# A change to a kernel

A Trainium2 kernel in raw Bass. Each change is traced through the code before it is run; then its result is given, and at the end why.

## The inputs

The reference program's inputs, by name, type and shape:

~~~text
L0_attn_x: float32 [2, 1024, 128]
L0_attn_W_q: float32 [128, 128]
L0_attn_W_k: float32 [128, 128]
L0_attn_W_v: float32 [128, 128]
L0_attn_W_o: float32 [128, 128]
L0_ffn_ln_gamma: float32 [128]
L0_ffn_ln_beta: float32 [128]
L0_ffn_fc1_q: int32 [128, 512]
L0_ffn_fc1_scales: float32 [1, 512]
L0_ffn_fc1_bias: float32 [512]
L0_ffn_fc2_q: int32 [512, 128]
L0_ffn_fc2_scales: float32 [4, 128]
L0_ffn_fc2_bias: float32 [128]
L1_attn_ln_gamma: float32 [128]
L1_attn_ln_beta: float32 [128]
L1_attn_Wq: float32 [128, 128]
L1_attn_bq: float32 [128]
L1_attn_Wk: float32 [128, 128]
L1_attn_bk: float32 [128]
L1_attn_Wv: float32 [128, 128]
L1_attn_bv: float32 [128]
L1_attn_Wo: float32 [128, 128]
L1_attn_bo: float32 [128]
L1_attn_mu: float32 [1, 1, 1, 1]
L1_ffn_w_gate: int32 [384, 128]
L1_ffn_w_up: int32 [384, 128]
L1_ffn_w_down: int32 [128, 384]
L2_attn_norm1_g: float32 [128]
L2_attn_norm1_b: float32 [128]
L2_attn_qkv_w: float32 [384, 128]
L2_attn_proj_w: float32 [128, 128]
L2_attn_proj_b: float32 [128]
L2_attn_norm2_g: float32 [128]
L2_attn_norm2_b: float32 [128]
L2_attn_fc1_w: float32 [512, 128]
L2_attn_fc1_b: float32 [512]
L2_attn_fc2_w: float32 [128, 512]
L2_attn_fc2_b: float32 [128]
L2_ffn_gate_w: float32 [16, 128]
L2_ffn_gate_bias: float32 [16]
L2_ffn_gate_proj: float32 [16, 176, 128]
L2_ffn_up_proj: float32 [16, 176, 128]
L2_ffn_down_proj: float32 [16, 128, 176]
L2_ffn_shared_gate_w: float32 [352, 128]
L2_ffn_shared_up_w: float32 [352, 128]
L2_ffn_shared_down_w: float32 [128, 352]
L3_attn_Wq: float32 [128, 128]
L3_attn_bq: float32 [128]
L3_attn_Wk: float32 [128, 128]
L3_attn_bk: float32 [128]
L3_attn_Wv: float32 [128, 128]
L3_attn_bv: float32 [128]
L3_attn_Wo: float32 [128, 128]
L3_attn_bo: float32 [128]
L3_ffn_Wr: float32 [128, 8]
L3_ffn_br: float32 [8]
L3_ffn_W1: float32 [8, 128, 512]
L3_ffn_b1: float32 [8, 512]
L3_ffn_W2: float32 [8, 512, 128]
L3_ffn_b2: float32 [8, 128]
~~~

## The kernel

This version passes the check below. Parts that the changes do not touch are left out, as marked.

~~~python
import concourse.bass as bass
from concourse import mybir
from contextlib import ExitStack
F32 = mybir.dt.float32
BF16 = mybir.dt.bfloat16
F32R = mybir.dt.float32r
I32 = mybir.dt.int32
ALU = mybir.AluOpType
ACT = mybir.ActivationFunctionType
AX = mybir.AxisListType
P = 128
D = 128
B = 2
S = 1024
TOK = B * S
NT = TOK // P
CH = 512
NC = TOK // CH
TPC = CH // P
# ... lines 20 to 24 left out
QH = S // CH
# ... lines 26 to 40 left out
NARENA = 32768
# ... lines 42 to 46 left out
RW = dict(fc2b=0, bv1=128, bo1=256, pb2=384, fc2b2=512, bkv3=640, bo3=896)
NROWS = 1024
WM = dict(q0=0, qs0=1, k0=2, ks0=3, v0=4, o0=5, q1=6, k1=7, v1=8, o1=9, q2=10, kv2=11, p2=13,
          q3=14, kv3=15, o3=17)
NW = 18
def sandwich(nc, x, w, cols, rows, rope, fc1q, fc2q, s2row, l1int, l2fc, r2w, r2b, moe2, moe2sel,
             r3w, r3b, moe3a, moe3b, consts, out):
    ctx = ExitStack()
    with ctx:
# ... lines 56 to 60 left out
        XH = sb("XH", [P, TOK])
        XN = sb("XN", [P, TOK])
        with nc.sbuf_tensor("SHARED", [P, NARENA + TOK], F32) as shared:
            pass
        ROUNDED = [(a, b, sb(f"ROUNDED{a}", [P, b - a], F32R)) for a, b in zip(PIECES, PIECES[1:])]
        ARENA, hT = shared[:, 0:NARENA], shared[:, NARENA:NARENA + TOK]
# ... lines 67 to 81 left out
        W = sb("W", [P, NW, D])
# ... lines 83 to 92 left out
        NMX, NBX = sb("NMX", [P, NT]), sb("NBX", [P, NT])
# ... lines 94 to 97 left out
        def bank(i, a=0, b=CH):
            return PS[:, i * CH + a:i * CH + b]
# ... lines 100 to 106 left out
        def chunk(buf, c):
            if isinstance(c, int):
                return buf[:, c * CH:(c + 1) * CH]
            return buf[:, bass.ds(c * CH, CH)]
# ... lines 111 to 142 left out
        v_own = sem("v_own")
# ... lines 144 to 147 left out
        k_root, pw_own = sem("k_root"), sem("pw_own")
        xn_ready = sem("xn_ready")
        xt_ready = sem("xt_ready")
        h_ready = sem("h_ready")
# ... lines 152 to 154 left out
        class Own:
# ... lines 156 to 160 left out
            def wait(self):
                self.eng.wait_ge(self.s, self.n)
            def link(self, ins):
                self.mark(ins)
                self.wait()
        class Edge:
            def __init__(self, name, slot=None, y=None, y_at=(4, 5, 6, 7), t_at=(0, 1, 0, 1), add=None,
                         inner=False, turn=True, eps2=None, keep=False, scale=1.0, bias=None, split=False,
# ... lines 169 to 171 left out
                self.scale, self.bias, self.split, self.pool_apply = scale, bias, split, pool_apply
# ... lines 173 to 175 left out
            def count(self, c, counted):
                return sum(counted(edges[n]) for n, k in ORDER[:ORDER.index((self.name, c)) + 1])
            def n_y(self, c):
                return self.count(c, lambda e: e.norm_y)
            def n_x(self, c):
                return self.count(c, lambda e: e.turn)
            def n_keep(self, c):
                return self.count(c, lambda e: e.keep)
            def n_scale(self, c):
                return self.count(c, lambda e: e.turn and not e.pool_apply)
# ... lines 186 to 201 left out
            for t in tiles(c):
                ins = dve.bn_aggr(mv[:, t, :], st[:, t * 6:t * 6 + 6])
            return ins
        def dve_y(dve, own, e, c):
            e.wait_y(dve, c)
            if e.add is not None:
                own.wait()
                own.link(dve.scalar_tensor_tensor(out=chunk(XH, c), in0=bank(e.y_at[c]), scalar=e.add,
                                                  in1=chunk(XH, c), op0=ALU.mult, op1=ALU.add))
            dve_stats(dve, own, STY, MVY[:, e.slot], e.y_tile, c).then_inc(y_var, 1)
        def dve_x(dve, own, e, c):
            if e.norm_y:
                dve.wait_ge(y_root, e.n_y(c))
                for t in tiles(c):
                    ins = dve.scalar_tensor_tensor(out=tile(X, t), in0=e.y_tile(t), scalar=RSY[:, e.slot, t:t + 1],
                                                   in1=tile(X, t), op0=ALU.mult, op1=ALU.add)
                ins.then_inc(x_sum, 1)
# ... lines 219 to 224 stand in the diff
            if e.turn:
                dve_stats(dve, own, STX, MVX, lambda t: tile(e.stream(), t), c).then_inc(x_var, 1)
        def dve_keep(dve, own, e, c):
            dve.wait_ge(k_root, e.n_keep(NC - 1) // NC)
            for t in tiles(c):
                ins = dve.tensor_scalar(tile(XH, t), tile(X, t), MVX[:, t, 0:1], RSK[:, t:t + 1],
                                        ALU.subtract, ALU.mult)
            own.mark(ins)
        def dve_shift(dve, own, c):
            own.link(dve.tensor_tensor(SHP[:, :, :], MVY[:, :, four(c), 0].rearrange("p e t -> p t e"),
                                       RSY[:, :, four(c)].rearrange("p e t -> p t e"), ALU.mult))
            own.link(dve.tensor_reduce(out=SHT[:, four(c)], in_=SHP[:, :, :], axis=AX.X, op=ALU.add))
            x3 = chunk(X, c).rearrange("p (t d) -> p t d", d=D)
            dve.tensor_tensor(x3, x3, SHT[:, four(c)].unsqueeze(2).broadcast_to([P, TPC, D]), ALU.subtract)\
               .then_inc(x_done, 1)
        def dve_edge(dve, own, e, before=lambda c: None):
            for s in range(NC + 1):
# ... lines 242 to 245 left out
                if 0 <= s - 1 < NC:
                    dve_x(dve, own, e, s - 1)
            for c in range(NC if e.keep else 0):
                dve_keep(dve, own, e, c)
        def pool_y(own, e, c):
            pool, k = own.eng, four(c)
            pool.wait_ge(y_var, e.n_y(c))
            own.link(pool.tensor_scalar(VEY[:, k], MVY[:, e.slot, k, 1], 1.0, EPS, ALU.mult, ALU.add))
            pool.tensor_tensor(RSY[:, e.slot, k], VEY[:, k], ROOT[:, k], ALU.pow).then_inc(y_root, 1)
        def pool_x(own, e, c):
            pool, k = own.eng, four(c)
            a, b = (1.0, EPS) if e.eps2 is None else (1.0 + EPS2[e.eps2], EPS * EPS2[e.eps2])
            pool.wait_ge(x_var, e.n_x(c))
            own.mark(pool.tensor_scalar(NMX[:, k], MVX[:, k, 0], -1.0, None, ALU.mult))
            own.link(pool.tensor_scalar(VEX[:, k], MVX[:, k, 1], a, b, ALU.mult, ALU.add))
            own.link(pool.tensor_tensor(RSX[:, k], VEX[:, k], ROOT[:, k], ALU.pow))
            if e.pool_apply:
                for t in tiles(c):
                    ins = pool.tensor_scalar(tile(XN, t), tile(e.stream(), t), NMX[:, t:t + 1], RSX[:, t:t + 1],
                                             ALU.add, ALU.mult)
                ins.then_inc(xn_ready, 1)
            else:
                pool.tensor_tensor(NBX[:, k], NMX[:, k], RSX[:, k], ALU.mult).then_inc(x_scale, 1)
# ... lines 269 to 272 left out
        def pool_edge(own, e):
            for s in range(NC + 1):
                if e.norm_y and s < NC:
                    pool_y(own, e, s)
                if 0 <= s - 1 < NC:
                    pool_x(own, e, s - 1)
            if e.keep:
                pool_keep(own)
        def act_apply(act, e, c):
            act.wait_ge(x_scale, e.n_scale(c))
            for t in tiles(c):
                ins = act.activation(tile(XN, t), tile(e.stream(), t), ACT.Identity, scale=RSX[:, t:t + 1],
                                     bias=NBX[:, t:t + 1])
            ins.then_inc(xn_ready, 1)
        def act_turned(act, e, c):
            act.wait_ge(xt_ready, e.n_x(c))
            src = bank(e.t_at[c])
            if e.split:
                act.activation(chunk(XH, c), src, ACT.Copy)
                ins = act.activation(chunk(hR, c), src, ACT.Copy)
            elif e.bias is None:
                ins = act.activation(chunk(hT, c), src, ACT.Copy)
            else:
                ins = act.activation(chunk(hT, c), src, ACT.Identity, scale=e.scale, bias=e.bias)
            ins.then_inc(h_ready, 1)
# ... lines 298 to 310 left out
        def pe_turn_x(pe, e, c):
            pe.wait_ge(xn_ready, e.n_x(c))
            for t in tiles(c):
                ins = pe.transpose(bank(e.t_at[c], t % TPC * D, t % TPC * D + D), tile(XN, t), ident[:, :])
            ins.then_inc(xt_ready, 1)
        def pe_edge(pe, e, then=lambda c: None):
            for c in range(NC):
                pe_turn_x(pe, e, c)
# ... lines 319 to 321 left out
        A = {}
        def sems(L, names):
            for nm in names.split():
                A[L, nm] = sem(f"L{L}_{nm}")
        COMMON = "proj qf rope part0 res part1 part2 vt vall q_wr ld0 ld1 vg o_sb aT aTs "
# ... lines 327 to 357 left out
        def pe_values(pe, L, c, vbias):
            if vbias is not None:
                pe_bias(pe, bank(4 + c), vbias, D)
            for t in tiles(c):
                dst = PS[:, 4 * CH + t * D:4 * CH + (t + 1) * D]
                ins = pe.matmul(dst, tile(hT, t), W[:, WM[f"v{L}"], :], start=vbias is None,
# ... lines 364 to 378 left out
        def pe_qkv0(pe):
            pe_turn_x(pe, edges[0], 0)
            pe_turn_x(pe, edges[0], 1)
            pe.wait_ge(w_in, 16)
            for c in range(NC):
                if c == 0:
                    pe.wait_ge(h_ready, 1)
                elif c == 1:
                    pe_turn_x(pe, edges[0], 2)
                    pe_turn_x(pe, edges[0], 3)
                    pe.wait_ge(h_ready, NC)
                else:
                    pe.wait_ge(A[0, "qf"], 2 * (c - 1))
                for m, name in enumerate(("q0", "qs0", "k0", "ks0")):
                    ins = pe.matmul(qkv0_bank(c, m), W[:, WM[name], :], chunk(hT, c), start=True, stop=True)
# ... lines 394 to 423 left out
        def pe_qkv1(pe, e):
            for c in range(NC):
                pe_turn_x(pe, e, c)
                pe.wait_ge(h_ready, e.n_x(c))
                pe_values(pe, 1, c, RW["bv1"])
                if c:
                    pe.wait_ge(A[1, "qf"], 2 * c)
                pe.matmul(bank(2), W[:, WM["q1"], :], chunk(hT, c), start=True, stop=True)
                pe.matmul(bank(3), W[:, WM["k1"], :], chunk(hT, c), start=True, stop=True)\
                  .then_inc(A[1, "proj"], 1)
        def act_qkv1(act, c):
# ... lines 435 to 438 left out
            for m in range(2):
                act.activation(QF[m], bank(2 + m), ACT.Identity, bias=col(("bq1", "bk1")[m]))\
# ... lines 441 to 490 left out
        def pe_attention_end(pe, L, out_w, bias):
# ... lines 492 to 501 left out
            for c in range(NC):
                pe.wait_ge(A[L, "aTs"], c + 1)
                for t in tiles(c):
                    pe_y(pe, t, [(tile(hT, t), W[:, WM[out_w], :])], bias)
                if c + 2 < NC:
                    turn(c + 2)
        def pe_y(pe, t, pairs, bias, at=4 * CH, ready=None):
            dst = PS[:, at + t * D:at + (t + 1) * D]
            if bias is not None and t % TPC == 0:
                pe_bias(pe, PS[:, at + t * D:at + t * D + CH], bias, D)
            for n, (a, b) in enumerate(pairs):
                ins = pe.matmul(dst, a, b, start=bias is None and n == 0,
                                stop=n == len(pairs) - 1 and (bias is None or t % TPC == TPC - 1))
            if t % TPC == TPC - 1:
                ins.then_inc(ready or y_ready, 1)
        def act_attention_end(act, L):
            for c in range(NC):
                act.wait_ge(A[L, "aT"], c + 1)
                act.activation(chunk(hT, c), bank(c % 2), ACT.Copy).then_inc(A[L, "aTs"], 1)
# ... lines 521 to 911 left out
        HID4 = [arena(23552 + 2048 * i, 2048).rearrange("p (m n) -> p m n", n=CH) for i in range(2)]
        LI = arena(0, 1152).bitcast(I32)
        LF = arena(1152, 1152)
        L2A = arena(22720, 512)
        L2B = arena(32256, 512)
# ... lines 917 to 943 left out
        def late(eng, upto):
            for part in range(upto + 1):
                eng.wait_ge(late_in[part], 16 * N_LATE[part])
        def sp_late(sp):
            sp.wait_ge(A[1, "pv"], QH * KT * NG)
            for part, loads in enumerate((
                    ((LI, l1int),),
                    ((L2A, l2fc[:, 0:512]), (L2B, l2fc[:, 512:1024]), (arena(3328, 48), r2w), (arena(3376, H + D), r2b)),
# ... lines 952 to 954 left out
            late(sp, 2)
            last = R2 * (NC - 1)
            for part, e0, e1 in ((3, 0, 2), (4, 2, 4), (5, 4, E3)):
                k = slice(e0 * F3, e1 * F3)
                sp.wait_ge(A[5, "gm"], last + min(R2, SHARED5 - (-e1 * F3 // P)))
                if part == 5:
                    sp.wait_ge(A[5, "um"], N5)
                sp.dma_start(M3A[:, k], moe3a[:, k]).then_inc(late_in[part], 16)
                sp.wait_ge(A[5, "um"], last + min(R2, SHARED5 - (-(18880 - 17984 + e1 * F3) // P)))
                if part == 4:
                    sp.wait_ge(A[5, "um"], N5)
                    sp.dma_start(SEL3, r3w.bitcast(BF16)).then_inc(late_in[part], 16)
                sp.dma_start(M3B[:, k], moe3b[:, k]).then_inc(late_in[part], 16)
            for part in (3, 4, 5):
                sp.wait_ge(late_in[part], 16 * N_LATE[part])
        YB = {n: NC * n for n in range(9)}
        def ffn_sems(n):
            for nm in ("f_w", "f_mm", "f_act"):
# ... lines 973 to 996 stand in the diff
            for m in range(4):
                act.wait_ge(A[n, "f_mm"], 4 * c + m + 1)
                act.activation(hid[c % 2][:, m, :], bank(2 + m % 2), func, bias=bias(m),
                               scale=scale(m) if scale else 1.0).then_inc(A[n, "f_act"], 1)
        def dve_dequant0(dve):
            dve.wait_ge(f0_in, 48)
            dve.tensor_scalar(FW1, FQ1, 128.0, None, ALU.subtract)
            dve.scalar_tensor_tensor(out=FW2, in0=FQ2, scalar=128.0, in1=FS2, op0=ALU.subtract,
                                     op1=ALU.mult).then_inc(A[1, "f_w"], 1)
        for nm in ("w", "mm", "sg", "mul"):
            A[3, nm] = sem(f"S3_{nm}")
        M3 = 3
        HID3 = [work(1536 * i, 1536).rearrange("p (m n) -> p m n", n=CH) for i in range(2)]
        SG3 = [work(3072 + 512 * i, 512) for i in range(2)]
        def pe_glu(pe, e):
            def down(c):
                pe.wait_ge(A[3, "mul"], M3 * c + M3)
                for i in range(TPC):
                    pe_y(pe, TPC * c + i, [(HID3[c % 2][:, m, i * P:i * P + P],
                                            LF[:, 768 + m * D:768 + m * D + D]) for m in range(M3)], None)
            for c in range(NC):
                pe_turn_x(pe, e, c)
                if c == 0:
                    pe.wait_ge(A[3, "w"], 1)
                pe.wait_ge(h_ready, e.n_x(c))
                for m in range(M3):
# ... lines 1023 to 1025 left out
                    pe.matmul(bank(2), LF[:, m * P:m * P + P], chunk(hT, c), start=True, stop=True)\
# ... lines 1027 to 1029 left out
                    pe.matmul(bank(3), LF[:, 384 + m * P:384 + m * P + P], chunk(hT, c),
                              start=True, stop=True).then_inc(A[3, "mm"], 1)
                if c:
                    down(c - 1)
            down(NC - 1)
# ... lines 1035 to 1044 left out
                dve.wait_ge(A[3, "mm"], 2 * n + 2)
                if m == 0 and c >= 2:
                    dve.wait_ge(y_ready, YB[3] + c - 1)
                dve.tensor_tensor(HID3[c % 2][:, m, :], SG3[n % 2], bank(3), ALU.mult)\
                   .then_inc(A[3, "mul"], 1)
        NJ = 3 * NC
        T1 = [work(512 * i, 512) for i in range(2)]
        T2 = [work(1024 + 512 * i, 512) for i in range(2)]
        QFT = work(2048, TOK)
        KF = work(4096, TOK)
        VF = work(6144, NT * 130).rearrange("p (t e) -> p t e", e=130)
        KVB = [work(8224 + 144 * i, 144) for i in range(2)]
        RD = work(8512, 32)
        for nm in ("mm", "exp", "feat", "kv", "kvb", "l_mm", "o", "aT", "aTs", "pj"):
            A[4, nm] = sem(f"S4_{nm}")
        for nm in ("mm", "exp", "vf", "feat", "kv", "kvb", "aT", "aTs"):
            A[6, nm] = sem(f"S6_{nm}")
        def job_bank(c, i):
# ... lines 1063 to 1069 stand in the diff
                if c == 0:
# ... lines 1071 to 1077 stand in the diff
                    for k in range(2 if i else 0):
                        t = TPC * c + 2 * (i - 1) + k
                        ins = pe.matmul(job_bank(c, i)[:, k * 256:k * 256 + 256], tile(hT, t),
                                        W[:, WM["kv2"]:WM["kv2"] + 2, :].rearrange("p a b -> p (a b)"),
                                        start=True, stop=True)
                    ins.then_inc(A[4, "mm"], 1)
            def kv(b):
                pe.wait_ge(A[4, "feat"], 3 * QH * (b + 1))
                for k in range(KT):
                    t = b * KT + k
                    ins = pe.matmul(bank(4 + 2 * b, 0, D + 1), tile(KF, t), VF[:, t, 0:D + 1],
                                    start=k == 0, stop=k == KT - 1)
                ins.then_inc(A[4, "kv"], 1)
# ... lines 1091 to 1097 stand in the diff
                                        KVB[c // QH], start=True, stop=True)
                    ins.then_inc(A[4, "l_mm"], 1)
            def turn(c):
                pe.wait_ge(A[4, "o"], 2 * c + 2)
                for t in tiles(c):
                    ins = pe.transpose(bank(c % 2, t % TPC * D, t % TPC * D + D), tile(XN, t), ident[:, :])
                ins.then_inc(A[4, "aT"], 1)
            def project(c):
# ... lines 1106 to 1129 stand in the diff
                src, t1 = job_bank(c, i), T1[j % 2]
                act.wait_ge(A[4, "mm"], j + 1)
                if i:
                    t = TPC * c + 2 * (i - 1)
                    act.activation(VF[:, t:t + 2, 0:D], pair_view(src, 1), ACT.Copy)
                    src, t1 = pair_view(src, 0), pair_view(t1, 0)
                if j >= 2:
                    act.wait_ge(A[4, "feat"], j - 1)
                act.activation(t1, src, ACT.Exp).then_inc(A[4, "exp"], 1)
        def dve_linear(dve, own, c):
            for i in range(3):
                j = 3 * c + i
                src, t1, t2 = job_bank(c, i), T1[j % 2], T2[j % 2]
                dst = chunk(QFT, c)
                if i:
                    at = c * CH + (i - 1) * 256
                    dst = KF[:, at:at + 256].rearrange("p (t e) -> p t e", t=2)
                    src, t1, t2 = pair_view(src, 0), pair_view(t1, 0), pair_view(t2, 0)
                dve.wait_ge(A[4, "exp"], j + 1)
# ... lines 1149 to 1156 stand in the diff
            dve.tensor_scalar(KVB[b][:, D:D + H], HEADM, bank(4 + 2 * b, D, D + 1), None, ALU.mult)\
               .then_inc(A[4, "kvb"], 1)
        def act_linear_norm(act):
            for c in range(NC):
                act.wait_ge(A[4, "aT"], c + 1)
                act.activation(chunk(hT, c), bank(c % 2), ACT.Copy).then_inc(A[4, "aTs"], 1)
        def dve_linear_norm(dve, own, c):
            r = RD.rearrange("p (t h) -> p t h", t=2)
            for i in range(2 * c, 2 * c + 2):
                dve.wait_ge(A[4, "l_mm"], i + 1)
                v = bank(2 + i % 2).rearrange("p (t e) -> p t e", t=2)
                if i:
                    dve.wait_ge(A[4, "o"], i)
                own.link(dve.tensor_scalar(r, v[:, :, D:D + H], 1e-6, None, ALU.add))
                own.link(dve.reciprocal(r, r))
                dve.tensor_tensor(XN[:, i * 256:i * 256 + 256].rearrange("p (t h d) -> p t h d", t=2, h=H),
                                  v[:, :, 0:D].rearrange("p t (h d) -> p t h d", h=H),
# ... lines 1174 to 1183 left out
        def pe_lin_features(pe, c, part):
            if part == 0:
                pe.wait_ge(h_ready, edges[6].n_x(c))
                if c:
                    pe.wait_ge(A[6, "vf"], 2 * c)
                pe.matmul(bank(6), W[:, WM["q3"], :], chunk(hT, c), start=True, stop=True).then_inc(A[6, "mm"], 1)
            else:
                pe.wait_ge(A[6, "exp"], 3 * c + 1)
            kv = W[:, WM["kv3"]:WM["kv3"] + 2, :].rearrange("p a b -> p (a b)")
            pe_bias(pe, bank(7 - part), RW["bkv3"], 2 * D)
            for k in range(2):
                t = TPC * c + 2 * part + k
                ins = pe.matmul(bank(7 - part, k * 256, k * 256 + 256), tile(hT, t), kv, start=False, stop=k == 1)
            ins.then_inc(A[6, "mm"], 1)
        def act_lin_features(act, c, part):
            if part == 0:
                act.wait_ge(A[6, "mm"], 3 * c + 1)
                if c:
                    act.wait_ge(A[6, "feat"], 3 * c)
                act.activation(TA6[0], bank(6), ACT.Exp, bias=col("bq3"))
                act.activation(TA6[1], bank(6), ACT.Relu, bias=col("bq3")).then_inc(A[6, "exp"], 1)
# ... lines 1205 to 1207 left out
            if part:
                act.wait_ge(A[6, "feat"], 3 * c + 1)
            act.activation(t1, src[:, :, 0:D], ACT.Exp)
            act.activation(t2, src[:, :, 0:D], ACT.Relu).then_inc(A[6, "exp"], 1)
            if c == 2 and part == 0:
                act.wait_ge(A[6, "kv"], 1)
            t = TPC * c % KT + 2 * part
            act.activation(VF6[:, t:t + 2, :], src[:, :, D:2 * D], ACT.Copy).then_inc(A[6, "vf"], 1)
        def dve_lin_features(dve, c, part):
            b = c % QH
            if part == 0:
# ... lines 1219 to 1221 left out
                dve.scalar_tensor_tensor(out=QF6[:, b * CH:b * CH + CH], in0=TA6[0], scalar=1.0, in1=TA6[1],
                                         op0=ALU.min, op1=ALU.add).then_inc(A[6, "feat"], 1)
# ... lines 1224 to 1226 left out
            dve.scalar_tensor_tensor(out=KF6[:, at:at + 256], in0=t1, scalar=1.0, in1=t2,
                                     op0=ALU.min, op1=ALU.add).then_inc(A[6, "feat"], 1)
        def pe_lin_kv(pe, b):
            pe.wait_ge(A[6, "feat"], 6 * b + 6)
# ... lines 1231 to 1233 left out
            ins.then_inc(A[6, "kv"], 1)
        def dve_lin_kv(dve, b):
            dve.wait_ge(A[6, "kv"], b + 1)
# ... lines 1237 to 1245 left out
        def pe_lin_proj(pe, b):
            for c in range(QH * b, QH * b + QH):
                pe.wait_ge(A[6, "aTs"], c + 1)
                for t in tiles(c):
                    pe_y(pe, t, [(tile(hT, t), W[:, WM["o3"], :])], RW["bo3"], at=(6 + c % QH - c) * CH)
        def act_lin_out(act, b):
            for c in range(QH * b, QH * b + QH):
                act.wait_ge(A[6, "aT"], c + 1)
                act.activation(chunk(hT, c), bank(6 + c % QH), ACT.Copy).then_inc(A[6, "aTs"], 1)
        def dve_top_k(dve, own, vals, e, k, sel, best, tmp, nt=NT):
# ... lines 1256 to 1280 left out
        for n in (5, 7):
            for nm in ("lg", "sc", "sc2", "cw", "cwT", "cwTs") if n == 7 else ("lg", "sc", "cw", "cwT", "cwTs"):
                A[n, nm] = sem(f"S{n}_{nm}")
# ... lines 1284 to 1288 left out
        def pe_logits(pe, c):
            pe.wait_ge(h_ready, edges[5].n_x(c))
# ... lines 1291 to 1309 left out
        def dve_clear5(dve, own):
# ... lines 1311 to 1314 left out
            own.wait()
# ... lines 1316 to 1357 left out
        def dve_route5_c(dve, own, b):
            own.wait()
# ... lines 1360 to 1370 left out
        def dve_route5_d(dve, own, b):
            own.wait()
# ... lines 1373 to 1377 left out
        for nm in ("htl", "w", "w_own", "gm", "um", "sg", "t", "p", "hi", "h", "dm", "ot"):
            A[5, nm] = sem(f"S5_{nm}")
        HL5 = [work_rounded(512 * i, 512) for i in range(2)]
        TM5 = [work(1024 + 512 * i, 512) for i in range(2)]
        HD5 = [work_rounded(2048 + 512 * i, 512) for i in range(2)]
        OT5 = work(3072, TOK)
        spare = KS_ALL[:, :, :, :].rearrange("p a b n -> p (a b n)").bitcast(F32)
        PR5 = [spare[:, CH * i:CH * i + CH] for i in range(2)]
        SG5 = [spare[:, CH * (2 + i):CH * (3 + i)] for i in range(2)]
        for nm in ("htl", "w", "w_own"):
            A[7, nm] = sem(f"S7_{nm}")
        def pool_split_weights(pool, stage, n, raw, hi, rest):
            pool.tensor_copy(hi, raw).then_inc(A[stage, "w_own"], 1)
            pool.wait_ge(A[stage, "w_own"], n + 1)
            pool.tensor_tensor(rest, raw, hi.bitcast(F32), ALU.subtract).then_inc(A[stage, "w"], 1)
        RP = 5
        ORDER5 = [22, 23, 24] + list(range(22))
# ... lines 1395 to 1401 stand in the diff
            return (R2 - SHARED5) * c + max(0, r - SHARED5)
        def pool_split5(pool, m, k):
            raw, hi, rest = dict(g=(MG, MGH, MGL), u=(MU, MUH, MUL), d=(MD, MDH, MDL))[m]
            at = slice(k * RP * P, (k + 1) * RP * P)
            pool_split_weights(pool, 5, W5[m, k], raw[:, at], hi[:, at], rest[:, at])
        def pe_split5(pe, c, r, names):
            k = ORDER5[r] // RP
            if c == 0 and (r == 0 or ORDER5[r - 1] // RP != k):
                pe.wait_ge(A[5, "w"], max(W5[m, k] for m in names) + 1)
        def pool_rest_of_h(pool, n, c):
            pool.wait_ge(h_ready, edges[n].n_x(c))
            pool.tensor_tensor(chunk(HTL[n], c), chunk(XH, c), chunk(hR, c).bitcast(F32), ALU.subtract)\
                .then_inc(A[n, "htl"], 1)
        def pe_parts(pe, dst, w, x, start, stop):
            pe.matmul(dst, w[0], x[0], start=start, stop=False)
            pe.matmul(dst, w[0], x[1], start=False, stop=False)
            return pe.matmul(dst, w[1], x[0], start=False, stop=stop)
# ... lines 1419 to 1424 left out
        def pe_moe5(pe):
            def down(i):
                c, r = divmod(i, R2)
                pe.wait_ge(A[5, "h"], i + 1)
                pe_split5(pe, c, r, "d")
                if r == 0 and c:
                    pe.wait_ge(A[5, "ot"], c)
                k = slice(ORDER5[r] * D, ORDER5[r] * D + D)
                pe_parts(pe, bank(5), (MDH[:, k], MDL[:, k]), (HD5[i % 2], HL5[i % 2]),
                         r == 0, r == R2 - 1).then_inc(A[5, "dm"], 1)
            for i in range(N5):
                c, r = divmod(i, R2)
                x = (chunk(hR, c), chunk(HTL[5], c))
# ... lines 1438 to 1447 left out
                if r >= SHARED5:
# ... lines 1449 to 1452 left out
                    ins = pe.matmul(bank(4), SEL2[:, k], chunk(CWT, c), start=True, stop=True)
                ins.then_inc(A[5, "um"], 1)
                if i >= 2:
                    down(i - 2)
                pe_beside_moe5(pe, c, r)
            down(N5 - 2)
            down(N5 - 1)
        def pe_beside_moe5(pe, c, r):
# ... lines 1461 to 1464 left out
            if c and r == (9 if c == 3 else 4):
                if c == 3:
                    pe.wait_ge(A[7, "lgs"], 2)
                elif c == 2:
                    pe.wait_ge(A[6, "vf"], 2)
                pe_turn_y(pe, edges[6], c - 1, OT5, A[5, "ot"], c)
            if c and r == (17 if c == 3 else 9):
                pe_turn_x(pe, edges[6], c - 1)
# ... lines 1473 to 1482 left out
            if c == 3 and r == 4:
                pe_turn_x(pe, edges[7], 0)
            if c == 3 and r == 5:
                pe_turn_x(pe, edges[7], 1)
# ... lines 1487 to 1492 left out
        def act_moe5(act):
# ... lines 1494 to 1498 left out
            def out(c):
                act.wait_ge(A[5, "dm"], R2 * c + R2)
                act.activation(chunk(OT5, c), bank(5), ACT.Copy).then_inc(A[5, "ot"], 1)
            for i in range(N5):
# ... lines 1503 to 1506 left out
                elif i >= 2:
# ... lines 1508 to 1563 left out
        def dve_beside_moe5(dve, own, c, r):
# ... lines 1565 to 1574 left out
            if c and r == (12 if c == 3 else 6):
                dve_x(dve, own, edges[6], c - 1)
# ... lines 1577 to 1585 left out
            if c == 3 and r == 0:
                dve_x(dve, own, edges[7], 0)
            if c == 3 and r == 1:
                dve_x(dve, own, edges[7], 1)
# ... lines 1590 to 1598 left out
        def pool_from_moe5(pool, pw):
            pool_y(pw, edges[6], 0)
            pool_x(pw, edges[6], 0)
            pool_y(pw, edges[6], 1)
            pool_x(pw, edges[6], 1)
            for c in range(2):
                pool_y(pw, edges[7], c)
            for c in range(2):
                pool_x(pw, edges[7], c)
            pool_y(pw, edges[6], 2)
            pool_x(pw, edges[6], 2)
# ... lines 1610 to 1614 left out
            pool_y(pw, edges[6], 3)
            pool_x(pw, edges[6], 3)
# ... lines 1617 to 1622 left out
            for c in range(2, 4):
                pool_y(pw, edges[7], c)
            for c in range(2, 4):
                pool_x(pw, edges[7], c)
            for c in range(2, 4):
                pool_rest_of_h(pool, 7, c)
            for c in range(NC):
                pool_y(pw, edges["end"], c)
# ... lines 1631 to 1634 left out
        for nm in ("hm", "ge", "hi", "lo", "w2", "wr", "ye", "ca", "cb", "cc", "acc", "lgs"):
# ... lines 1636 to 1652 left out
        def pe_logits7(pe, c):
            pe.wait_ge(h_ready, edges[7].n_x(c))
# ... lines 1655 to 1700 left out
        def pe_moe7(pe):
            pe.wait_ge(A[7, "cwTs"], 1)
            pe_turn_y(pe, edges[6], 3, OT5, A[5, "ot"], NC)
            def second(i):
# ... lines 1705 to 1713 left out
                pe_parts(pe, bank(3 + n % 2), (M3BH[:, at], M3BL[:, at]), (HG7[i % RING7], HL7[i % RING7]),
                         k == 0, k == 3).then_inc(A[7, "w2"], 1)
            def spread(n):
# ... lines 1717 to 1723 left out
                pe.matmul(bank(5), SEL3[:, e * P:e * P + P], chunk(CWT, c), start=True, stop=True)\
                  .then_inc(A[7, "wr"], 1)
            for i in range(N7 + 8):
                c, m = divmod(i, M7)
                if i < N7:
# ... lines 1729 to 1735 left out
                    pe_parts(pe, bank(i % 3), (M3AH[:, at], M3AL[:, at]), (chunk(hR, c), chunk(HTL[7], c)),
# ... lines 1737 to 1743 left out
        def pe_beside_moe7(pe, c, m):
# ... lines 1745 to 1748 left out
            if c == 0 and m == 10:
                pe.wait_ge(A[6, "vf"], 5)
                pe_turn_x(pe, edges[6], 3)
# ... lines 1752 to 1761 left out
            if c == 1 and m == 9:
                pe_turn_x(pe, edges[7], 2)
            if c == 1 and m == 10:
                pe_turn_x(pe, edges[7], 3)
# ... lines 1766 to 1778 left out
        def act_moe7(act):
            for i in range(N7 + 5):
                c, m = divmod(i, M7)
                if i < N7:
# ... lines 1783 to 1785 left out
                    act.activation(GE7[i % RING7], bank(i % 3), ACT.Gelu, bias=col("eb1", m)).then_inc(A[7, "ge"], 1)
                if 1 <= i < N7 + 1:
                    n = i - 1
                    act.wait_ge(A[7, "ge"], n + 1)
                    if n >= RING7:
                        act.wait_ge(A[7, "w2"], n - RING7 + 1)
                    act.activation(HG7[n % RING7], GE7[n % RING7], ACT.Copy).then_inc(A[7, "hi"], 1)
                if i % 4 == 0 and 8 <= i:
                    n = (i - 8) // 4
                    act.wait_ge(A[7, "w2"], 4 * n + 4)
                    if n >= 2:
                        act.wait_ge(A[7, "cb"], n - 1)
                    act.activation(YE7[n % 2], bank(3 + n % 2), ACT.Identity, bias=col("eb2", n % E3))\
# ... lines 1799 to 1823 left out
        def dve_moe7(dve, own):
            dve_y(dve, own, edges[6], 3)
            dve_x(dve, own, edges[6], 3)
            def station(n, k):
# ... lines 1828 to 1833 left out
                elif k == 1:
# ... lines 1835 to 1839 left out
                elif k == 2:
# ... lines 1841 to 1844 left out
                    dst = chunk(ACC7, c) if e == 0 else CC7
                    dve.tensor_tensor(dst, CB7, bank(5), ALU.mult).then_inc(A[7, "cc"], 1)
                elif e:
                    dve.wait_ge(A[7, "cc"], n + 1)
                    dve.tensor_tensor(chunk(ACC7, c), chunk(ACC7, c), CC7, ALU.add).then_inc(A[7, "acc"], 1)
            for i in range(N7 + 9):
                c, m = divmod(i, M7)
                if i < N7:
                    dve.wait_ge(A[7, "hi"], i + 1)
                    if i >= RING7:
                        dve.wait_ge(A[7, "w2"], i - RING7 + 1)
# ... lines 1856 to 1861 left out
        def dve_end(dve, own, c):
            dve_y(dve, own, edges["end"], c)
            dve_x(dve, own, edges["end"], c)
            dve_shift(dve, own, c)
        def dve_beside_moe7(dve, own, c, m):
# ... lines 1867 to 1879 left out
            if c == 1 and m == 3:
                dve_x(dve, own, edges[7], 2)
            if c == 1 and m == 5:
                dve_x(dve, own, edges[7], 3)
# ... lines 1884 to 1894 left out
            if c == 2 and m == 18:
                dve_x(dve, own, edges["end"], 0)
# ... lines 1897 to 1899 left out
            if c == 2 and m == 22:
                dve_x(dve, own, edges["end"], 1)
# ... lines 1902 to 1904 left out
            if c == 3 and m == 18:
                dve_x(dve, own, edges["end"], 2)
                dve_shift(dve, own, 2)
        edges = {0: Edge(0, t_at=(0, 1, 2, 3)),
                 1: Edge(1, 0, y_ready, eps2=1, keep=True, scale=col("g0"), bias=col("b0")),
                 2: Edge(2, 1, y_ready, add=0.5, eps2=2, scale=col("g1"), bias=col("bb1")),
                 3: Edge(3, 2, y_ready),
                 4: Edge(4, 3, y_ready, eps2=1, keep=True, scale=col("g2a"), bias=col("b2a")),
                 "4b": Edge("4b", None, A[4, "pj"], inner=True, scale=col("g2b"), bias=col("b2b")),
# ... lines 1914 to 1917 left out
        def turned(n):
            return edges[n].n_x(NC - 1)
# ... lines 1920 to 1922 left out
        def _(sp):
# ... lines 1924 to 1946 left out
        def _(pool):
# ... lines 1948 to 1950 left out
            pw = Own(pool, pw_own)
            pw.mark(pool.memset(ROOT[:, :], -0.5))
# ... lines 1953 to 1955 left out
                                   base=0, pattern=[[-1, P]], channel_multiplier=1).then_inc(cbase, 1)
            for par in range(2):
                pool.memset(Vg[par][:, :, :, HD:VC], 0.0).then_inc(p_own, 1)
                pool.wait_ge(p_own, 3 + par)
                ins = pool.memset(Vg[par][:, :, :, HD:HD + 1], 1.0)
            ins.then_inc(p_own, 1)
            pool.wait_ge(p_own, 5)
            pool_edge(pw, edges[0])
            split(pool, 0)
            pool.wait_ge(A[0, "vall"], NC)
            pool_bias_rows(pw)
            pool_attend0(pool)
            pool.wait_ge(A[0, "vg"], NG)
            pool_fill1(pool)
            pool_edge(pw, edges[1])
            pool_edge(pw, edges[2])
            pool.wait_ge(A[1, "vall"], NC)
# ... lines 1973 to 1987 stand in the diff
        @block.tensor
        def _(pe):
            pe.wait_ge(cbase, NBASE)
            pe_qkv0(pe)
            pe_attend0(pe)
            pe_attention_end(pe, 0, "o0", None)
            pe.wait_ge(A[1, "f_w"], 1)
            pe.wait_ge(cbase, NBASE + 1)
            pe_ffn(pe, 1, edges[1], FW1, FW2, HID0, RW["fc2b"])
            pe_qkv1(pe, edges[2])
            pe.wait_ge(A[1, "qf"], 2 * NC)
            pe.wait_ge(A[1, "vall"], NC)
            pe.wait_ge(A[1, "ld0"], LD)
# ... lines 2001 to 2008 stand in the diff
                pe_logits(pe, QH * b)
                pe_logits(pe, QH * b + 1)
            late(pe, 2)
            pe.wait_ge(A[5, "sc"], B)
            pe_moe5(pe)
            pe_moe7(pe)
        @block.scalar
        def _(act):
            act_edge(act, edges[0])
            act.wait_ge(c_in, 48)
            act_split(act, 0, 0)
            act_stack0(act)
            act_split(act, 0, 1)
            for c in range(NC):
                act_values(act, 0, c)
            act_attend0(act)
            act_attention_end(act, 0)
# ... lines 2026 to 2033 left out
            act_rolled(act, edges["4b"], lambda c: act_ffn(act, 4, c, HID4, ACT.Gelu, None,
# ... lines 2035 to 2048 left out
        def _(dve):
# ... lines 2050 to 2055 left out
            dve.wait_ge(c_in, 48)
            dve_mu_rows(dve, own)
            dve_attend0(dve)
            dve_edge(dve, own, edges[1])
            dve_edge(dve, own, edges[2])
            for c in range(NC):
                dve_qkv1(dve, c)
            dve_gated(dve)
            dve.wait_ge(late_in[0], 16 * N_LATE[0])
            dve.tensor_scalar(LF, LI, 1.0 / 127.0, None, ALU.mult).then_inc(A[3, "w"], 1)
            dve_edge(dve, own, edges[3])
            dve_glu(dve, 0)
            dve.memset(VF[:, :, D:D + 1], 1.0)
            late(dve, 1)
            e4 = edges[4]
            for c in range(NC):
                if c + 1 < NC:
                    dve_glu(dve, c + 1)
# ... lines 2074 to 2092 stand in the diff
            dve_route5_a(dve, own, 0)
            dve_route5_b(dve, own, 0)
            dve_route5_c(dve, own, 0)
            dve_route5_d(dve, own, 0)
            dve_moe5(dve, own)
            dve_moe7(dve, own)
_OUTS = [((B, S, D), "float32")]
def layout(inputs):
    import numpy as np
    f = {k: np.ascontiguousarray(v) for k, v in inputs.items()}
    swap = np.arange(D) ^ 1
    T = lambda a: a.T
    w = [T(f["L0_attn_W_q"]), T(f["L0_attn_W_q"][swap]), T(f["L0_attn_W_k"]), T(f["L0_attn_W_k"][swap]),
         T(f["L0_attn_W_v"]), T(f["L0_attn_W_o"]),
         T(f["L1_attn_Wq"]), T(f["L1_attn_Wk"]), T(f["L1_attn_Wv"]), T(f["L1_attn_Wo"]),
         T(f["L2_attn_qkv_w"][0:128]), T(f["L2_attn_qkv_w"][128:256]), T(f["L2_attn_qkv_w"][256:384]),
         T(f["L2_attn_proj_w"]),
# ... lines 2110 to 2151 left out
    down = rows_of(f["L2_ffn_down_proj"].transpose(0, 2, 1), T(f["L2_ffn_shared_down_w"]))
    moe2 = np.stack([T(rows_of(f["L2_ffn_gate_proj"], f["L2_ffn_shared_gate_w"])),
                     T(rows_of(f["L2_ffn_up_proj"], f["L2_ffn_shared_up_w"])), tiles(down)])
# ... lines 2155 to 2188 left out
~~~

## The check

Each version is built for the chip and then run in the instruction-level simulator with its race detector on. The run must end, and the outputs must be finite and agree with the reference within bounds. A version can fail by a data race, a semaphore race, a deadlock, NaN or inf, wrong values, a read of memory that it has not written, or a refusal by the build. The simulator fills memory that was never written with NaN and refuses most reads of bytes that still belong to an earlier tile.

## Change 1, to the kernel above

~~~diff
--- before.py
+++ after.py
@@ -219,6 +219,7 @@
                 dve.wait_ge(x_sum, e.n_y(c))
             elif e.inner:
                 e.wait_y(dve, c)
+                own.wait()
                 own.link(dve.tensor_tensor(chunk(XH, c), chunk(XH, c), bank(e.y_at[c]), ALU.add))
             else:
                 dve.wait_ge(x_in[c], 16)
@@ -973,24 +974,26 @@
                 A[n, nm] = sem(f"S{n}_{nm}")
         ffn_sems(1)
         ffn_sems(4)
+        def pe_ffn_up(pe, n, e, w1, c):
+            pe_turn_x(pe, e, c)
+            pe.wait_ge(h_ready, e.n_x(c))
+            for u in range(4 * c, 4 * c + 4):
+                if u >= 2:
+                    pe.wait_ge(A[n, "f_act"], u - 1)
+                m = u % 4
+                pe.matmul(bank(2 + u % 2), w1[:, m * P:m * P + P], chunk(hT, c), start=True, stop=True)\
+                  .then_inc(A[n, "f_mm"], 1)
+        def pe_ffn_down(pe, n, w2, hid, bias, c):
+            pe.wait_ge(A[n, "f_act"], 4 * c + 4)
+            for i in range(TPC):
+                pe_y(pe, TPC * c + i, [(hid[c % 2][:, m, i * P:i * P + P], w2[:, m * D:m * D + D])
+                                       for m in range(4)], bias)
         def pe_ffn(pe, n, e, w1, w2, hid, bias):
-            def down(c):
-                pe.wait_ge(A[n, "f_act"], 4 * c + 4)
-                for i in range(TPC):
-                    pe_y(pe, TPC * c + i, [(hid[c % 2][:, m, i * P:i * P + P], w2[:, m * D:m * D + D])
-                                           for m in range(4)], bias)
             for c in range(NC):
-                pe_turn_x(pe, e, c)
-                pe.wait_ge(h_ready, e.n_x(c))
-                for u in range(4 * c, 4 * c + 4):
-                    if u >= 2:
-                        pe.wait_ge(A[n, "f_act"], u - 1)
-                    m = u % 4
-                    pe.matmul(bank(2 + u % 2), w1[:, m * P:m * P + P], chunk(hT, c), start=True, stop=True)\
-                      .then_inc(A[n, "f_mm"], 1)
+                pe_ffn_up(pe, n, e, w1, c)
                 if c:
-                    down(c - 1)
-            down(NC - 1)
+                    pe_ffn_down(pe, n, w2, hid, bias, c - 1)
+            pe_ffn_down(pe, n, w2, hid, bias, NC - 1)
         def act_ffn(act, n, c, hid, func, scale, bias):
             if c >= 2:
                 act.wait_ge(y_ready, YB[n] + c - 1)
@@ -1063,7 +1066,7 @@
             return bank(2 + (3 * c + i) % 2)
         def pair_view(v, half):
             return v.rearrange("p (t e) -> p t e", t=2)[:, :, half * D:half * D + D]
-        def pe_linear(pe, e):
+        def pe_linear(pe, e, e_ffn):
             def jobs(c):
                 pe_turn_x(pe, e, c)
                 pe.wait_ge(h_ready, e.n_x(c))
@@ -1071,7 +1074,9 @@
                     late(pe, 1)
                 for i in range(3):
                     j = 3 * c + i
-                    if j >= 2:
+                    if c == NC - 1 and i < 2:
+                        pe.wait_ge(A[4, "o"], 4 - i)
+                    elif j >= 2:
                         pe.wait_ge(A[4, "feat"], j - 1)
                     if i == 0:
                         ins = pe.matmul(job_bank(c, i), W[:, WM["q2"], :], chunk(hT, c), start=True, stop=True)
@@ -1091,7 +1096,11 @@
             def out(c):
                 pe.wait_ge(A[4, "kvb"], c // QH + 1)
                 for i in range(2 * c, 2 * c + 2):
-                    if i >= 2:
+                    if i in (0, 1):
+                        pe.wait_ge(A[4, "feat"], 9 - i)
+                    elif i in (4, 5):
+                        pe.wait_ge(A[4, "feat"], NJ - 5 + i)
+                    else:
                         pe.wait_ge(A[4, "o"], i - 1)
                     for k in range(2):
                         ins = pe.matmul(bank(2 + i % 2, k * 256, k * 256 + D + H), tile(QFT, 2 * i + k),
@@ -1106,24 +1115,30 @@
                 pe.wait_ge(A[4, "aTs"], c + 1)
                 for t in tiles(c):
                     pe_y(pe, t, [(tile(hT, t), W[:, WM["p2"], :])], RW["pb2"], ready=A[4, "pj"])
-            for c in range(QH + 1):
-                jobs(c)
+            jobs(0)
+            jobs(1)
             kv(0)
-            jobs(QH + 1)
-            pe.wait_ge(A[4, "feat"], NJ)
+            jobs(2)
             out(0)
             out(1)
-            kv(1)
+            jobs(3)
             turn(0)
             turn(1)
+            kv(1)
             project(0)
             project(1)
             out(2)
             out(3)
             turn(2)
             turn(3)
+            pe.wait_ge(A[4, "aTs"], 3)
+            pe_ffn_up(pe, 4, e_ffn, L2A, 0)
             project(2)
             project(3)
+            for c in range(1, NC):
+                pe_ffn_up(pe, 4, e_ffn, L2A, c)
+                pe_ffn_down(pe, 4, L2B, HID4, RW["fc2b2"], c - 1)
+            pe_ffn_down(pe, 4, L2B, HID4, RW["fc2b2"], NC - 1)
         def act_linear(act, c):
             for i in range(3):
                 j = 3 * c + i
@@ -1149,8 +1164,6 @@
                 own.link(dve.tensor_scalar(t2, t1, 1.0, None, ALU.min))
                 dve.scalar_tensor_tensor(out=dst, in0=src, scalar=1.0, in1=t2, op0=ALU.add, op1=ALU.max)\
                    .then_inc(A[4, "feat"], 1)
-            if c == QH:
-                dve_kv_blocks(dve, 0)
         def dve_kv_blocks(dve, b):
             dve.wait_ge(A[4, "kv"], b + 1)
             dve.tensor_tensor(KVB[b][:, 0:D], bank(4 + 2 * b, 0, D), BLOCKM, ALU.mult)
@@ -1395,7 +1408,6 @@
         SHARED5 = 3
         SPLITS5 = [("g", 4), ("u", 4), ("d", 4), ("g", 0), ("u", 0), ("d", 0), ("g", 1), ("u", 1), ("d", 1),
                    ("g", 2), ("u", 2), ("d", 2), ("g", 3), ("u", 3), ("d", 3)]
-        EARLY5 = 11
         W5 = {piece: n for n, piece in enumerate(SPLITS5)}
         def weighted(i):
             c, r = divmod(i, R2)
@@ -1973,15 +1985,28 @@
             pool_values1(pool)
             pool_edge(pw, edges[3])
             pool_edge(pw, edges[4])
+            late(pool, 2)
+            pieces = iter(SPLITS5)
+            def pool_splits(count):
+                for _ in range(count):
+                    pool_split5(pool, *next(pieces))
+            pool_splits(2)
             pool_edge(pw, edges["4b"])
-            late(pool, 2)
-            for m, k in SPLITS5[0:EARLY5]:
-                pool_split5(pool, m, k)
-            pool_edge(pw, edges[5])
+            pool_splits(6)
+            pool_y(pw, edges[5], 0)
+            pool_splits(3)
+            pool_y(pw, edges[5], 1)
+            pool_splits(1)
+            pool_x(pw, edges[5], 0)
+            pool_splits(1)
+            pool_y(pw, edges[5], 2)
+            pool_x(pw, edges[5], 1)
+            pool_y(pw, edges[5], 3)
+            pool_x(pw, edges[5], 2)
+            pool_x(pw, edges[5], 3)
             pool_rest_of_h(pool, 5, 0)
             pool.wait_ge(A[5, "cw"], 1)
-            for m, k in SPLITS5[EARLY5:]:
-                pool_split5(pool, m, k)
+            pool_splits(2)
             for c in range(1, NC):
                 pool_rest_of_h(pool, 5, c)
             pool_from_moe5(pool, pw)
@@ -2001,8 +2026,7 @@
             pe_gated(pe)
             pe_attention_end(pe, 1, "o1", RW["bo1"])
             pe_glu(pe, edges[3])
-            pe_linear(pe, edges[4])
-            pe_ffn(pe, 4, edges["4b"], L2A, L2B, HID4, RW["fc2b2"])
+            pe_linear(pe, edges[4], edges["4b"])
             for b in range(B):
                 pe_turn_x(pe, edges[5], QH * b)
                 pe_turn_x(pe, edges[5], QH * b + 1)
@@ -2074,19 +2098,25 @@
                 dve_y(dve, own, e4, c)
                 if c:
                     dve_x(dve, own, e4, c - 1)
+            dve_linear(dve, own, 0)
             dve_x(dve, own, e4, NC - 1)
-            for c in range(NC):
-                dve_linear(dve, own, c)
-            for c in range(NC):
-                dve_keep(dve, own, e4, c)
+            dve_linear(dve, own, 1)
+            dve_kv_blocks(dve, 0)
+            dve_linear(dve, own, 2)
             dve_linear_norm(dve, own, 0)
             dve_linear_norm(dve, own, 1)
+            dve_linear(dve, own, 3)
+            dve_keep(dve, own, e4, 0)
+            dve_keep(dve, own, e4, 1)
             dve_kv_blocks(dve, 1)
+            dve_x(dve, own, edges["4b"], 0)
+            dve_x(dve, own, edges["4b"], 1)
             dve_linear_norm(dve, own, 2)
-            dve_x(dve, own, edges["4b"], 0)
             dve_linear_norm(dve, own, 3)
-            for c in range(1, NC):
-                dve_x(dve, own, edges["4b"], c)
+            dve_keep(dve, own, e4, 2)
+            dve_keep(dve, own, e4, 3)
+            dve_x(dve, own, edges["4b"], 2)
+            dve_x(dve, own, edges["4b"], 3)
             dve_clear5(dve, own)
             dve_edge(dve, own, edges[5])
             late(dve, 2)
~~~

### Trace

1. The hunks, in order.
   - `dve_x`, inner branch: adds `own.wait()` before the XH add.
   - `pe_ffn` is split into `pe_ffn_up` (banks 0/1, 2/3, `f_mm`) and `pe_ffn_down` (banks 4 to 7).
   - `pe_linear` takes `e_ffn`. New waits guard banks 2 and 3: `o` at 4 - i, and `feat` at 9 - i and NJ - 5 + i. PE order changes, and FFN 4 is folded in.
   - `dve_linear` loses its call to `dve_kv_blocks`.
   - `EARLY5` goes. Pool splits are dealt out 2, 6, 3, 1, 1, 2, and `late(pool, 2)` moves before edge 4b.
   - The PE block drops `pe_ffn(4)`. The DVE block is reordered.

2. FFN split. For stage 1 the loop gives up(0), up(1), down(0), up(2), down(1), up(3), down(2), down(3), with the old waits. Nothing changes there.

3. Banks 2 and 3 in the jobs. Job j uses bank 2 + j%2.
   - j=0,1 have no wait, as before. j=2..8 wait `feat` >= j-1, the release of j-2.
   - c=3, i=0 is j=9, bank 3. Its last user is out i=3, and the wait is `o` >= 4, which is norm i=3.
   - c=3, i=1 is j=10, bank 2, last user out i=2, wait `o` >= 3.
   - j=11, bank 3, waits `feat` >= 10, which is j=9 consumed. All match.

4. Banks 2 and 3 in `out`.
   - i=0, bank 2: the last job is j=8, wait `feat` >= 9. i=1, bank 3: j=7, wait 8.
   - i=2,3 wait `o` >= 1, 2.
   - i=4, bank 2: j=10, wait 12-5+4 = 11. i=5, bank 3: j=11, wait 12.
   - i=6,7 wait `o` >= 5, 6.
   - QFT is covered as well: chunk 1 needs `feat` 4 and chunk 3 needs 10. The removed `pe.wait_ge(A[4, "feat"], NJ)` has its work done by these values.

5. Banks 4 to 7. Does kv(0) overwrite bank 4 before `dve_x(e4)` has read it? It waits `feat` >= 6, which follows `dve_linear(1)`, itself after `dve_x(e4, 3)` on DVE. kv(1), bank 6, waits `feat` >= 12. project(0), bank 4, follows the `kvb` >= 1 wait in out(0). project(2), bank 6, follows `kvb` >= 2 in out(2). FFN down(0), bank 4, follows up(1), whose `h_ready` needs the stats after 4b's XH add. down(3), bank 7, follows up(3), whose `h_ready` needs 4b chunk 3. All ordered.

6. Banks 0 and 1. turn(0) and turn(1) follow jobs(3), whose `h_ready` wait covers ACT's reads of the e4 transposes. turn(2) and turn(3) follow project(0) and project(1), which wait `aTs` 1 and 2. up(0) transposes into bank 0, last read for `aTs` 3, and `pe.wait_ge(A[4, "aTs"], 3)` stands in front. up(1) uses bank 1 after project(3) waited `aTs` 4. up(0)'s matmuls into banks 2 and 3 follow turn(3), which waited `o` >= 8.

7. hT and XN. ACT writes aT into hT chunk 0 after turn(0), issued after jobs(0). The Trainium skill's TensorE page has matmuls start and complete in program order, so jobs(0) has read it. 4b's rewrite of hT chunk 0 needs `xt_ready` from up(0), after project(0); chunks 2 and 3 likewise follow their projects. Norm c writes XN chunk c after `l_mm`, which follows jobs(c)'s transposes.

8. DVE order and deadlock. linear 0, x(3), linear 1, kv_blocks 0 (kv(0) issued, `feat` 6 given), linear 2, norms 0 and 1 (out(0) needs `feat` 9, given by linear 2), linear 3 (jobs(3) needs `o` 4, given). kv_blocks 1 needs kv(1), which waits only on turn(0), turn(1) and `feat` 12. x(4b,0) and x(4b,1) need project(0) and project(1), issued before out(2). Norms 2 and 3 then feed turn(2) and turn(3). No cycle between PE and DVE.

9. ACT in that chain. up(0) needs ACT to apply and turn 4b chunk 0, then run `act_ffn(0)`, while 4b chunk 2 awaits project(2), behind up(0). If `act_rolled` applied two chunks ahead, this would lock; one ahead closes, since x(4b,1) needs only project(1). Its body is left out, as is the order for edge 4, where x(3) now follows linear(0). This stays open, though a one-chunk roll fits the name and both DVE placements.

10. Keep against 4b. x(4b,0) rewrites MVX chunk 0; keep(0) and keep(1) have read chunks 0 and 1 before. keep(2) and keep(3) read MVX chunks 2 and 3, rewritten only by the later x(4b,2) and x(4b,3). The Pool's read in `pool_keep` is closed by `k_root`. XH is written by keep and read by the add on the same engine. The Trainium skill's VectorE page says the DRAIN does not make such a read safe; keep ends with `own.mark(ins)`, and the new `own.wait()` waits for that mark. That covers x(4b,0), which has only kv_blocks between, and x(4b,2), where keep(3) is adjacent but for it and x(4b,2) needs only marks of chunk 2.

11. Pool. The counts 2+6+3+1+1+2 = 15 equal the 15 pieces, in order, so the `w` and `w_own` values are unchanged. The edge 5 order y0, y1, x0, y2, x1, y3, x2, x3 equals `pool_edge`. Do pieces (g,4) and (u,4) land on KF, VF or other linear buffers still live? `HD5`, `HL5` and `OT5` are live beside the split weights, so work columns below 5120 look disjoint; VF, KVB and RD lie above. The array placements are left out. HID4 and L2A/L2B were already live for the first 11 pieces; (d,2) and (g,3) newly precede the end of FFN 4, and their place is also unseen. The loads behind `late(pool, 2)` have hidden waits too.

12. `pool_y(5,0)` needs down(0). Splits before it depend only on loads and Pool's own semaphore, so none blocks it.

13. Forecast. Every printed bank, count and chain closes. The riskiest printed access is DVE's XH add right after keep, closed by `own.wait()`; next is up(0) into bank 0, closed by the `aTs` >= 3 wait. The doubt left is in unseen lines: split placement (a race) and ACT's roll depth (a deadlock). The forecast is that the version passes.

Verdict before the run: it passes the check (chance of passing: 75 in 100).

### Result

The version passed the check. It also gave the right result on a Trainium2 chip.

## Why change 1 passed

A near version failed with a data race:

~~~text
RaceCondition: Single-core race (core 0)
READ(XH) without proper synchronization with prior op WRITE(XH) which is DVE instruction #964, but this READ is only synchronized with DVE instructions through #963.
Prior Instruction I-15522 : DVE TensorScalarPtr wait:S[k_root]>=2 out=[dt.float32@XH_set:[[2048, 128], [1, 128]]] in=[dt.float32@X_set:[[2048, 128], [1, 128]], dt.float32@MVX_set:[[32, 128], [1, 1]], dt.float32@RSK_set:[[16, 128], [1, 1]]] op0=AluOpType.subtract reverse0=False op1=AluOpType.mult reverse1=False apply_transpose=False is_tensor_scalar_addr=False is_scalar_tensor_tensor=False is_tensor_tensor_scan=False negate_second_output=False 
[cut]
~~~

From that version to this one:

~~~diff
--- before.py
+++ after.py
@@ -220,4 +220,5 @@
             elif e.inner:
                 e.wait_y(dve, c)
+                own.wait()
                 own.link(dve.tensor_tensor(chunk(XH, c), chunk(XH, c), bank(e.y_at[c]), ALU.add))
             else:
~~~

The easiest place to break is DVE's reuse of XH. `dve_keep(dve, own, e4, 0)` and `dve_keep(dve, own, e4, 1)` write it. After `dve_kv_blocks(dve, 1)`, `dve_x(dve, own, edges["4b"], 0)` reads and rewrites chunk 0. Keep ends with `own.mark(ins)`, which increments but waits for nothing. In the kernel before the change, `dve_linear_norm` stood between them, and its `own.link` waits covered the marks; the reorder took that cover away.

The added `own.wait()` restores it by waiting for the latest mark before the XH add. The near version differs only in that line. Its message names a READ(XH) against keep's write (`subtract`, `mult`, `wait:S[k_root]>=2`), synchronized only through #963.

The reader is likely x(4b,0). `dve_kv_blocks(dve, 1)` waits on kv(1), which waited for `feat` 12, so all of `dve_linear(3)` is covered and keep's first tile is the first DVE write that is not. x(4b,2) after keep(2) has the same shape.

The deciding rule is in the Trainium skill's VectorE page: the DRAIN does not make a same-engine read-after-write safe. The message enforces it. Banks 2 and 3 hold through the new `o` and `feat` waits.

The trace in hindsight. The forecast was right. Step 10 decided it: it found the keep-to-add pair on DVE, saw that only kv_blocks stands before x(4b,0) and that keep(3) is adjacent to x(4b,2), and closed both with `own.wait()`. The near version's race confirms that this line is needed. Step 9 rested on the left-out body of `act_rolled`; the pass settles that its roll depth causes no deadlock here. Step 11 rested on unseen split placements and hidden load waits; the pass shows no race there in the simulator, and the chip run gave the right result.

To carry over. When DVE work is reordered, list the waits inside each block that used to stand between a write ending in a bare `own.mark` and its next reader on the same engine, and check that one wait still covers that mark.
